# DLRM tower with CIN layers: staging space and schedule of the short-table split and the first one-hot build

A Trainium2 kernel in raw Bass, reviewed for correctness before it was run.

## The reference

~~~python
import numpy as np
import jax
import jax.numpy as jnp
def _softmax(x, axis=-1):
    return jax.nn.softmax(x, axis=axis)
def _gelu(x):
    return jax.nn.gelu(x, approximate=True)
def _silu(x):
    return jax.nn.silu(x)
def _sigmoid(x):
    return jax.nn.sigmoid(x)
def _layernorm(x, axis=-1, eps=1e-05):
    m = jnp.mean(x, axis=axis, keepdims=True)
    v = jnp.var(x, axis=axis, keepdims=True)
    return (x - m) / jnp.sqrt(v + eps)
def _scatter_add(tgt, idx, src, axis=0):
    return tgt.at[idx].add(src)
def _segment_sum(src, seg, n):
    return jax.ops.segment_sum(src, seg, n)
kernel_name = 'mk_dlrm_tower_d1_rec_r8_d1bef4'
def setup_inputs(seed: int=0):
    np.random.seed(seed)
    _w = jnp.asarray
    def _rec_inputs():
        import jax
        import jax.numpy as jnp
        _tk = jax.random.key(seed)
        dense_ctx = jax.random.normal(jax.random.fold_in(_tk, 190), (2048, 16), jnp.float32)
        ids = jnp.stack([jax.random.randint(jax.random.fold_in(_tk, 200 + f), (2048,), 0, v, jnp.int32) for f, v in enumerate([1250, 1250, 125000, 125000, 1000, 1250, 1250, 1000, 1250, 1000, 1250, 12500, 1250, 12500, 1250, 125000, 1250, 1250, 1250, 1000, 125000, 12500, 125000, 12500, 1000, 1250])], axis=1)
        tbl_0 = 0.05 * jax.random.normal(jax.random.fold_in(_tk, 500 + 0), (1250, 32), jnp.float32)
        tbl_1 = 0.05 * jax.random.normal(jax.random.fold_in(_tk, 500 + 1), (1250, 32), jnp.float32)
        tbl_2 = 0.05 * jax.random.normal(jax.random.fold_in(_tk, 500 + 2), (125000, 32), jnp.float32)
        tbl_3 = 0.05 * jax.random.normal(jax.random.fold_in(_tk, 500 + 3), (125000, 32), jnp.float32)
        tbl_4 = 0.05 * jax.random.normal(jax.random.fold_in(_tk, 500 + 4), (1000, 32), jnp.float32)
        tbl_5 = 0.05 * jax.random.normal(jax.random.fold_in(_tk, 500 + 5), (1250, 32), jnp.float32)
        tbl_6 = 0.05 * jax.random.normal(jax.random.fold_in(_tk, 500 + 6), (1250, 32), jnp.float32)
        tbl_7 = 0.05 * jax.random.normal(jax.random.fold_in(_tk, 500 + 7), (1000, 32), jnp.float32)
        tbl_8 = 0.05 * jax.random.normal(jax.random.fold_in(_tk, 500 + 8), (1250, 32), jnp.float32)
        tbl_9 = 0.05 * jax.random.normal(jax.random.fold_in(_tk, 500 + 9), (1000, 32), jnp.float32)
        tbl_10 = 0.05 * jax.random.normal(jax.random.fold_in(_tk, 500 + 10), (1250, 32), jnp.float32)
        tbl_11 = 0.05 * jax.random.normal(jax.random.fold_in(_tk, 500 + 11), (12500, 32), jnp.float32)
        tbl_12 = 0.05 * jax.random.normal(jax.random.fold_in(_tk, 500 + 12), (1250, 32), jnp.float32)
        tbl_13 = 0.05 * jax.random.normal(jax.random.fold_in(_tk, 500 + 13), (12500, 32), jnp.float32)
        tbl_14 = 0.05 * jax.random.normal(jax.random.fold_in(_tk, 500 + 14), (1250, 32), jnp.float32)
        tbl_15 = 0.05 * jax.random.normal(jax.random.fold_in(_tk, 500 + 15), (125000, 32), jnp.float32)
        tbl_16 = 0.05 * jax.random.normal(jax.random.fold_in(_tk, 500 + 16), (1250, 32), jnp.float32)
        tbl_17 = 0.05 * jax.random.normal(jax.random.fold_in(_tk, 500 + 17), (1250, 32), jnp.float32)
        tbl_18 = 0.05 * jax.random.normal(jax.random.fold_in(_tk, 500 + 18), (1250, 32), jnp.float32)
        tbl_19 = 0.05 * jax.random.normal(jax.random.fold_in(_tk, 500 + 19), (1000, 32), jnp.float32)
        tbl_20 = 0.05 * jax.random.normal(jax.random.fold_in(_tk, 500 + 20), (125000, 32), jnp.float32)
        tbl_21 = 0.05 * jax.random.normal(jax.random.fold_in(_tk, 500 + 21), (12500, 32), jnp.float32)
        tbl_22 = 0.05 * jax.random.normal(jax.random.fold_in(_tk, 500 + 22), (125000, 32), jnp.float32)
        tbl_23 = 0.05 * jax.random.normal(jax.random.fold_in(_tk, 500 + 23), (12500, 32), jnp.float32)
        tbl_24 = 0.05 * jax.random.normal(jax.random.fold_in(_tk, 500 + 24), (1000, 32), jnp.float32)
        tbl_25 = 0.05 * jax.random.normal(jax.random.fold_in(_tk, 500 + 25), (1250, 32), jnp.float32)
        _rk = jax.random.fold_in(_tk, 7)
        W_top1 = 0.0606339 * jax.random.normal(jax.random.fold_in(_tk, 801), (272, 512), jnp.float32)
        W_top2 = 0.0441942 * jax.random.normal(jax.random.fold_in(_tk, 802), (512, 256), jnp.float32)
        W_top3 = 0.0625 * jax.random.normal(jax.random.fold_in(_tk, 803), (256, 1), jnp.float32)
        b_top1 = jnp.zeros((512,), jnp.float32)
        b_top2 = jnp.zeros((256,), jnp.float32)
        return (dense_ctx, ids, tbl_0, tbl_1, tbl_2, tbl_3, tbl_4, tbl_5, tbl_6, tbl_7, tbl_8, tbl_9, tbl_10, tbl_11, tbl_12, tbl_13, tbl_14, tbl_15, tbl_16, tbl_17, tbl_18, tbl_19, tbl_20, tbl_21, tbl_22, tbl_23, tbl_24, tbl_25, W_top1, b_top1, W_top2, b_top2, W_top3)
    dense_ctx, ids, tbl_0, tbl_1, tbl_2, tbl_3, tbl_4, tbl_5, tbl_6, tbl_7, tbl_8, tbl_9, tbl_10, tbl_11, tbl_12, tbl_13, tbl_14, tbl_15, tbl_16, tbl_17, tbl_18, tbl_19, tbl_20, tbl_21, tbl_22, tbl_23, tbl_24, tbl_25, W_top1, b_top1, W_top2, b_top2, W_top3 = _rec_inputs()
    def _L0_rec_setup():
        import jax, jax.numpy as jnp
        import numpy as np
        M_FIELDS = 26
        H1 = 128
        H2 = 128
        BATCH = 256
        EMB_K = 32
        def _cin_layer(x_prev, x0, W, b):
            return jnp.einsum('bik,bjk,hij->bhk', x_prev, x0, W) + b[None, :, None]
        key = jax.random.key(seed)
        k0, k1, k2, k3, k4 = jax.random.split(key, 5)
        inputs = jax.random.normal(k0, (BATCH, M_FIELDS, EMB_K), dtype=jnp.float32)
        W1 = jax.random.normal(k1, (H1, M_FIELDS, M_FIELDS), dtype=jnp.float32) * 0.05
        b1 = jax.random.normal(k2, (H1,), dtype=jnp.float32) * 0.05
        W2 = jax.random.normal(k3, (H2, H1, M_FIELDS), dtype=jnp.float32) * 0.05
        b2 = jax.random.normal(k4, (H2,), dtype=jnp.float32) * 0.05
        return {'inputs': inputs, 'W1': W1, 'b1': b1, 'W2': W2, 'b2': b2}
    _L0_rec_all = _L0_rec_setup()
    _L0_rec_in = {k: v for k, v in _L0_rec_all.items() if k in ('W1', 'b1', 'W2', 'b2')}
    del _L0_rec_all
    return {'dense_ctx': dense_ctx, 'ids': ids, 'tbl_0': tbl_0, 'tbl_1': tbl_1, 'tbl_2': tbl_2, 'tbl_3': tbl_3, 'tbl_4': tbl_4, 'tbl_5': tbl_5, 'tbl_6': tbl_6, 'tbl_7': tbl_7, 'tbl_8': tbl_8, 'tbl_9': tbl_9, 'tbl_10': tbl_10, 'tbl_11': tbl_11, 'tbl_12': tbl_12, 'tbl_13': tbl_13, 'tbl_14': tbl_14, 'tbl_15': tbl_15, 'tbl_16': tbl_16, 'tbl_17': tbl_17, 'tbl_18': tbl_18, 'tbl_19': tbl_19, 'tbl_20': tbl_20, 'tbl_21': tbl_21, 'tbl_22': tbl_22, 'tbl_23': tbl_23, 'tbl_24': tbl_24, 'tbl_25': tbl_25, 'W_top1': W_top1, 'b_top1': b_top1, 'W_top2': W_top2, 'b_top2': b_top2, 'W_top3': W_top3, 'L0_rec_W1': _L0_rec_in['W1'], 'L0_rec_b1': _L0_rec_in['b1'], 'L0_rec_W2': _L0_rec_in['W2'], 'L0_rec_b2': _L0_rec_in['b2']}
def reference(dense_ctx, ids, tbl_0, tbl_1, tbl_2, tbl_3, tbl_4, tbl_5, tbl_6, tbl_7, tbl_8, tbl_9, tbl_10, tbl_11, tbl_12, tbl_13, tbl_14, tbl_15, tbl_16, tbl_17, tbl_18, tbl_19, tbl_20, tbl_21, tbl_22, tbl_23, tbl_24, tbl_25, W_top1, b_top1, W_top2, b_top2, W_top3, L0_rec_W1, L0_rec_b1, L0_rec_W2, L0_rec_b2):
    import jax
    import jax.numpy as jnp
    def _L0_rec_ref(inputs, W1, b1, W2, b2):
        import jax, jax.numpy as jnp
        import numpy as np
        M_FIELDS = 26
        H1 = 128
        H2 = 128
        BATCH = 256
        EMB_K = 32
        def _cin_layer(x_prev, x0, W, b):
            return jnp.einsum('bik,bjk,hij->bhk', x_prev, x0, W) + b[None, :, None]
        x1 = _cin_layer(inputs, inputs, W1, b1)
        x2 = _cin_layer(x1, inputs, W2, b2)
        res = jnp.concatenate([x1, x2], axis=1)
        return jnp.sum(res, axis=-1)
    e = jnp.stack([tbl_0[ids[:, 0]], tbl_1[ids[:, 1]], tbl_2[ids[:, 2]], tbl_3[ids[:, 3]], tbl_4[ids[:, 4]], tbl_5[ids[:, 5]], tbl_6[ids[:, 6]], tbl_7[ids[:, 7]], tbl_8[ids[:, 8]], tbl_9[ids[:, 9]], tbl_10[ids[:, 10]], tbl_11[ids[:, 11]], tbl_12[ids[:, 12]], tbl_13[ids[:, 13]], tbl_14[ids[:, 14]], tbl_15[ids[:, 15]], tbl_16[ids[:, 16]], tbl_17[ids[:, 17]], tbl_18[ids[:, 18]], tbl_19[ids[:, 19]], tbl_20[ids[:, 20]], tbl_21[ids[:, 21]], tbl_22[ids[:, 22]], tbl_23[ids[:, 23]], tbl_24[ids[:, 24]], tbl_25[ids[:, 25]]], axis=1)
    z = _L0_rec_ref(e, L0_rec_W1, L0_rec_b1, L0_rec_W2, L0_rec_b2)
    z = z.reshape(z.shape[0], -1)
    h = jnp.concatenate([z, dense_ctx], axis=1)
    h = jnp.maximum(h @ W_top1 + b_top1, 0.0)
    h = jnp.maximum(h @ W_top2 + b_top2, 0.0)
    y = h @ W_top3
    return y
_drawn_inputs = setup_inputs
def setup_inputs(seed=0):
    import zlib
    import numpy as np
    out = dict(_drawn_inputs(seed))
    spreads = {'b_top1': (0.0, 2.0), 'b_top2': (0.0, 0.8)}
    factors = {'tbl_0': 8.0,
     'tbl_1': 8.0,
     'tbl_2': 8.0,
     'tbl_3': 8.0,
     'tbl_4': 8.0,
     'tbl_5': 8.0,
     'tbl_6': 8.0,
     'tbl_7': 8.0,
     'tbl_8': 8.0,
     'tbl_9': 8.0,
     'tbl_10': 8.0,
     'tbl_11': 8.0,
     'tbl_12': 8.0,
     'tbl_13': 8.0,
     'tbl_14': 8.0,
     'tbl_15': 8.0,
     'tbl_16': 8.0,
     'tbl_17': 8.0,
     'tbl_18': 8.0,
     'tbl_19': 8.0,
     'tbl_20': 8.0,
     'tbl_21': 7.662,
     'tbl_22': 8.0,
     'tbl_23': 8.0,
     'tbl_24': 8.0,
     'tbl_25': 8.0,
     'L0_rec_W1': 8.0,
     'L0_rec_W2': 4.091,
     'dense_ctx': 5.559}
    for name, (base, spread) in spreads.items():
        noise = np.random.default_rng([zlib.crc32(name.encode()), seed]).standard_normal(out[name].shape)
        drawn = base * np.exp(spread * noise) if base else spread * noise
        out[name] = jnp.asarray(drawn.astype(out[name].dtype))
    for name, factor in factors.items():
        out[name] = (out[name] * factor).astype(out[name].dtype)
    return out
~~~

## The kernel before

This version passed the check below.

Parts that the change does not touch are left out, as marked.

~~~python
from contextlib import ExitStack
import concourse.bass as bass
from concourse import mybir
fp32 = mybir.dt.float32
int32 = mybir.dt.int32
bf16 = mybir.dt.bfloat16
fp32r = mybir.dt.float32r
ALU = mybir.AluOpType
ACT = mybir.ActivationFunctionType
NP = 128
B, F, K = 2048, 26, 32
H = 128
ND = 16
N1, N2 = 512, 256
TILES = B // NP
Q = NP // K
GROUPS = NP // Q
HALF = GROUPS // 2
UNIT = 2
UNITS = GROUPS // UNIT
BANK = 512
HF = F // 2
def tri(r):
    return r * (r + 1) // 2
NPAIR = tri(HF)
CONST = NPAIR
FIELD0 = 96
ROWS = FIELD0 + HF
ONE = F
TS = F + 1
LOW = 64
UPPER = CONST + 1 - LOW
SMALL = 7
TALL = 10
P28, N28 = 0, HF - 1
NU_LAST, MU_SMALL, MU_TALL = 0, 1, 1 + SMALL
P1, N1S = P28 + N28, 4
CROSS = [(0, 4), (4, 7), (7, 10), (10, 13)]
ONE_UPPER = [(1, 3), (2, 3)]
NPACK = P1 + N1S
KP = 96 + UPPER
V_ONE, V_P1 = 0, 1
V_OTHER = V_P1 + N1S
V_OWN = V_OTHER + HF
V_P28 = V_OWN + HF - SMALL
NV = V_P28 + N28
PARTS = 3
SHORTS = 3
def short_fields(rows):
    return sorted(sorted(range(F), key=lambda f: rows[f])[:SHORTS])
def build(nc, dense_ctx, ids, short_ids, tables, W_top1, b_top1, W_top2, b_top2, W_top3, W1, b1, W2, b2, out):
    ctx = ExitStack()
    with ctx:
        def sb(name, shape, dt=fp32):
            return ctx.enter_context(nc.sbuf_tensor(name, shape, dt))
        def sem(name):
            return ctx.enter_context(nc.semaphore(name))
        SHORT = short_fields([table.shape[0] for table in tables])
        SHORT_ROWS = tables[SHORT[0]].shape[0]
        assert all(tables[f].shape[0] == SHORT_ROWS for f in SHORT)
        CHUNK = max(n for n in range(1, NP + 1) if SHORT_ROWS % n == 0)
        CHUNKS = SHORT_ROWS // CHUNK
        idx = [sb(f"idx{n}", [NP, F], int32) for n in range(2)]
        emb = [sb(f"emb{n}", [NP, F * K]) for n in range(2)]
        embT = [sb(f"embT{n}", [NP, F * GROUPS]) for n in range(2)]
        diag = sb("diag", [NP, GROUPS, Q, F + 1])
        PAIRS_SIZE, PACK_SIZE = 2 * HALF * 2 * ROWS, 2 * NPACK * NP
        work = sb("work", [NP, PAIRS_SIZE + PACK_SIZE])
        pairs = work[:, 0:PAIRS_SIZE].rearrange("p (n g c x) -> p n g c x", n=2, g=HALF, c=2)
        packs = work[:, PAIRS_SIZE:PAIRS_SIZE + PACK_SIZE].rearrange("p (n s b) -> p n s b", n=2, s=NPACK)
        t_area = sb("t_area", [NP, 2 * 2 * TS * NP])
        tsum = t_area[:, :].rearrange("p (n s b) -> p n s b", n=2, s=2 * TS)
        v = sb("v", [NP, NV, H])
        ident = sb("ident", [NP, NP])
        top1_hi, top1_lo = (sb(f"top1_{part}", [NP, 2, N1], fp32r) for part in ("hi", "lo"))
        top1d = sb("top1d", [3 * K, N1 + N2], fp32r)
        top2_hi, top2_lo = (sb(f"top2_{part}", [NP, N1 // NP, N2], fp32r) for part in ("hi", "lo"))
        top3 = sb("top3", [NP, N2])
        b2k = sb("b2k", [NP, 1])
        denseT = sb("denseT", [3 * K, B], fp32r)
        z_hi, z_lo = (sb(f"z_{part}", [NP, 2, 2, NP], fp32r) for part in ("hi", "lo"))
        h1_hi, h1_lo = (sb(f"h1_{part}", [NP, 2, N1], fp32r) for part in ("hi", "lo"))
        y = sb("y", [NP, TILES])
        yT = sb("yT", [TILES, NP])[:, :]
        zero = sb("zero", [NP, 1])
        table_parts = sb("table_parts", [CHUNK, SHORTS, CHUNKS, PARTS, K], bf16)
        ids_all = sb("ids_all", [CHUNK, SHORTS, NP], int32)
        ids_left = sb("ids_left", [CHUNK, SHORTS, NP], bf16)
        onehot = sb("onehot", [CHUNK, CHUNKS, SHORTS, NP], bf16)
        first_row_int, first_row = sb("first_row_int", [NP, 1], int32), sb("first_row", [NP, 1])
        moved = work[:, 0:F * F * HF].rearrange("p (c x y z) -> p c x y z", c=2, x=HF, y=F)
        assert F * F * HF <= PAIRS_SIZE + PACK_SIZE
        T_SIZE = 2 * TS * NP
        cut = [0, 0]
        def part_of_tsum(n, size):
            cut[n] += size
            assert cut[n] <= T_SIZE
            return t_area[:, n * T_SIZE + cut[n] - size:n * T_SIZE + cut[n]]
        w2raw = part_of_tsum(0, H * F).rearrange("p (i m) -> p i m", m=F)
        w1raw = part_of_tsum(0, F * F).rearrange("p (r c) -> p r c", c=F)
        w2T = part_of_tsum(1, F * H).rearrange("p (m h) -> p m h", h=H)
        w1p = part_of_tsum(1, 2 * (NPAIR + 1)).rearrange("p (c x) -> p c x", c=2)
        w1s = [part_of_tsum(1, F * HF).rearrange("p (y z) -> p y z", y=F) for c in range(2)]
        top1_raw = part_of_tsum(0, 2 * N1).rearrange("p (a n) -> p a n", a=2)
        extra0 = sb("extra0", [NP, F, NPAIR])
        raw_tables, raw_left = (extra0[0:CHUNK, :, :].rearrange("p y x -> p (y x)")[:, n * SHORTS * CHUNKS * K:(n + 1) * SHORTS * CHUNKS * K]
                                .rearrange("p (j c k) -> p j c k", j=SHORTS, c=CHUNKS) for n in range(2))
        extra = [extra0[:, :, :], part_of_tsum(1, F * NPAIR).rearrange("p (y x) -> p y x", y=F)]
        dense, dense_hi, dense_lo = (v[:, s:s + TILES * K // H, :].rearrange("p s (t c) -> p (s t) c", c=K)
                                     for s in (0, 4, 8))
        top_raw = v[0:3 * K, 12:12 + (N1 + N2) // H, :].rearrange("p s h -> p (s h)")
        assert 12 + (N1 + N2) // H <= V_OWN
        assert F * F * HF <= PAIRS_SIZE + PACK_SIZE // 2
        top2_raw = packs[:, 1, 0:8, :].rearrange("p (a s) b -> p a (s b)", a=N1 // NP)
        dense_hiT, dense_loT = (packs[:, 1, s:s + TILES * K // NP, :].rearrange("p s (t c) -> p (s t) c", c=K)
                                for s in (8, 12))
        psum = ctx.enter_context(nc.psum_tensor("psum", [NP, 8, BANK], fp32))
        T_BANKS = 3
        z_ps, h2_ps, rows_ps = (psum[:, n, :] for n in (3, 6, 7))
        yT_ps = rows_ps
        h1_ps = psum[:, 4:6, :].rearrange("p c (a n b) -> p (c a) n b", n=2, b=NP)
        w1_in, w2_in, b1_in, b2_in = sem("w1_in"), sem("w2_in"), sem("b1_in"), sem("b2_in")
        dense_in, top_in = sem("dense_in"), sem("top_in")
        idx_in = [sem(f"idx_in{n}") for n in range(2)]
        gathered = [[sem(f"gathered{n}_{c}") for c in range(2)] for n in range(2)]
        short_in = sem("short_in")
        ids_in = sem("ids_in")
        rows_known = sem("rows_known")
        left_ready = sem("left_ready")
        onehot_ready = sem("onehot_ready")
        rows_full, rows_ready = sem("rows_full"), sem("rows_ready")
        ident_zero, ident_ready = sem("ident_zero"), sem("ident_ready")
        zero_ready, diag_zero = sem("zero_ready"), sem("diag_zero")
        dense_pad = sem("dense_pad")
        dense_ready = sem("dense_ready")
        dve_own = sem("dve_own")
        sym_ready = sem("sym_ready")
        prep_full = sem("prep_full")
        prep_out = sem("prep_out")
        extra_ready = sem("extra_ready")
        consts_ready = sem("consts_ready")
        embT_ready, diag_ready = sem("embT_ready"), sem("diag_ready")
        pairs_ready = sem("pairs_ready")
        pieces_out, packs_ready = sem("pieces_out"), sem("packs_ready")
        t_full, t_out = sem("t_full"), sem("t_out")
        z_full, z_out = sem("z_full"), sem("z_out")
        h1_full, h1_out = sem("h1_full"), sem("h1_out")
        top1_in, top1_ready = sem("top1_in"), sem("top1_ready")
        top2_in, top2_ready = sem("top2_in"), sem("top2_ready")
        z_lo_ready = sem("z_lo_ready")
        h1_lo_ready = sem("h1_lo_ready")
        h2_full, y_ready = sem("h2_full"), sem("y_ready")
        yT_full, yT_ready = sem("yT_full"), sem("yT_ready")
        stored = sem("stored")
        def rows_in(i, n, c):
            short = sum(f // HF == c for f in SHORT)
            return 16 * (HF - short) * (i + 1) + (16 * short if n == 0 else 0)
        w2T_jobs = [range(m, min(m + 4, F)) for m in range(0, F, 4)]
        v_jobs = [([("one", c, 0, CONST + 1 - c) for c in range(2)],
                   [(c, 1, 0, LOW, LOW * c, V_ONE) for c in range(2)]
                   + [(c, 1, LOW, CONST + 1 - c, 32 * ONE_UPPER[c][0], V_P1 + ONE_UPPER[c][1]) for c in range(2)])]
        for j, (lo, hi) in enumerate(CROSS):
            v_jobs.append(([("cross", 0, nu, HF) for nu in range(lo, hi)], [(0, hi - lo, 0, HF, 32 * j, V_P1)]))
        JOBS_W1 = len(v_jobs)
        for c in range(2):
            for lo in range(0, HF, 4):
                hi = min(lo + 4, HF)
                at = (32 * 2 * c, V_P28 + lo) if lo < N28 else (32 * (2 * c + 1), V_P28 + NU_LAST)
                v_jobs.append(([("other", c, nu, CONST + 1) for nu in range(lo, hi)],
                               [(0, hi - lo, 0, LOW, LOW * c, V_OTHER + lo), (0, hi - lo, LOW, CONST + 1, *at)]))
            for lo in range(0, HF, 4):
                moves = []
                for mu in range(lo, min(lo + 4, HF)):
                    rows = tri(mu + 1)
                    if mu < SMALL:
                        moves.append((mu - lo, 1, 0, rows, 32 * (2 * c + 1), V_P28 + MU_SMALL + mu))
                        continue
                    moves.append((mu - lo, 1, 0, min(rows, LOW), LOW * c, V_OWN + mu - SMALL))
                    if mu >= TALL:
                        moves.append((mu - lo, 1, LOW, rows, 32 * (2 * c + 1), V_P28 + MU_TALL + mu - TALL))
                v_jobs.append(([("own", c, mu, tri(mu + 1)) for mu in range(lo, min(lo + 4, HF))], moves))
        AFTER_W2T = len(w2T_jobs)
        AFTER_MOVED = AFTER_W2T + F
        AFTER_V0 = AFTER_MOVED + (JOBS_W1 + len(v_jobs)) // 2
        PREPS = AFTER_MOVED + len(v_jobs)
        def prep_bank(n):
            return psum[:, 4 + n % 4, :]
        block = ctx.enter_context(nc.Block())
        @block.sync
        def _(eng):
            def load_idx(t, n):
                eng.dma_start(idx[n][:, :], ids[bass.ts(t, NP), :]).then_inc(idx_in[n], 16)
            def load_ids_all(t):
                src = short_ids[:, bass.ts(t, NP)].rearrange("(o j) b -> o j b", o=1)
                eng.dma_start(ids_all[:, :, :], src.broadcast_to([CHUNK, SHORTS, NP])).then_inc(ids_in, 16)
            load_idx(0, 0)
            load_idx(1, 1)
            eng.dma_start(w2raw.rearrange("p i m -> p (i m)"), W2.rearrange("h i m -> h (i m)")).then_inc(w2_in, 16)
            eng.dma_start(w1raw.rearrange("p r c -> p (r c)"), W1.rearrange("h r c -> h (r c)")).then_inc(w1_in, 16)
            for j in range(SHORTS):
                eng.dma_start(raw_tables[:, j].rearrange("p c k -> p (c k)"),
                              tables[SHORT[j]].rearrange("(p c) k -> p (c k)", c=CHUNKS)).then_inc(short_in, 16)
            load_ids_all(1)
            for c in range(2):
# ... lines 205 to 211 left out
                eng.dma_start(top_raw[at + ND:at + ND + 1, N1:N1 + N2], b_top2.rearrange("(o n) -> o n", o=1)).then_inc(top_in, 16)
                eng.dma_start(top_raw[at + ND:at + ND + 1, 0:N1], b_top1.rearrange("(o n) -> o n", o=1)).then_inc(top_in, 16)
            eng.dma_start(top3[:, :], W_top3.rearrange("n o -> o n").broadcast_to([NP, N2])).then_inc(top_in, 16)
            eng.dma_start(top2_raw, W_top2.rearrange("(a p) n -> p a n", p=NP)).then_inc(top2_in, 16)
            def next_ids(i, n):
                t = 2 * i + n
                eng.wait_ge(embT_ready, 2 * t - 2)
                load_idx(t, n)
                load_ids_all(t)
            with eng.Fori(1, TILES // 2) as i:
                for n in range(2):
                    next_ids(i, n)
            eng.wait_ge(yT_ready, 1)
            eng.dma_start(out.rearrange("(t p) o -> t (p o)", p=NP), yT).then_inc(stored, 16)
            eng.wait_ge(stored, 16)
        LOADS_TOP = 10
        @block.gpsimd
        def _(eng):
            eng.memset(ident[:, :], 0.0).then_inc(ident_zero, 1)
            eng.wait_ge(ident_zero, 1)
            eng.affine_select(out=ident[:, :], in_=ident[:, :], compare_op=ALU.not_equal, fill=1.0, base=0,
                              pattern=[[-1, NP]], channel_multiplier=1).then_inc(ident_ready, 1)
            eng.iota(first_row_int[:, :], pattern=[[0, 1]], base=0, channel_multiplier=CHUNKS).then_inc(rows_known, 1)
            def gather(i, n):
                eng.wait_ge(idx_in[n], 16 * i + 16)
                eng.nop(nofuse=True)
                for f in range(F):
                    if f in SHORT and not (isinstance(i, int) and 2 * i + n == 0):
                        continue
                    eng.indirect_dma_start(
                        emb[n][:, f * K:(f + 1) * K], None, tables[f],
                        bass.IndirectOffsetOnAxis(ap=idx[n][:, f:f + 1], axis=0),
                    ).then_inc(gathered[n][f // HF], 16)
            gather(0, 0)
            gather(0, 1)
            with eng.Fori(1, TILES // 2) as i:
                for n in range(2):
                    eng.wait_ge(embT_ready, 2 * (2 * i + n - 1))
                    gather(i, n)
        @block.vector
        def _(eng):
            own = 0
            nc.vector.memset(zero[:, :], 0.0).then_inc(zero_ready, 1)
            nc.vector.memset(top_raw[:, :], 0.0)
            nc.vector.memset(dense, 1.0).then_inc(dense_pad, 1)
            eng.wait_ge(w1_in, 16)
            diagonal = w1raw.rearrange("p r c -> p (r c)")[:, 0:F * F:F + 1]
            nc.vector.tensor_scalar(diagonal, diagonal, 0.5, None, ALU.mult).then_inc(dve_own, 1)
            own += 1
            eng.wait_ge(dve_own, own)
            w1t = w1raw.rearrange("p r c -> p c r")
            for c in range(2):
                mine = slice(HF * c, HF * c + HF)
                for o in range(2):
                    rows = slice(HF * (c ^ o), HF * (c ^ o) + HF)
                    nc.vector.tensor_tensor(w1s[c][:, HF * o:HF * o + HF, :], w1raw[:, rows, mine],
                                            w1t[:, rows, mine], ALU.add)
                for r in range(HF):
                    rows, cols = HF * c + r, slice(HF * c, HF * c + r + 1)
                    last = nc.vector.tensor_tensor(w1p[:, c, tri(r):tri(r) + r + 1], w1raw[:, rows, cols],
                                                   w1t[:, rows, cols], ALU.add)
            last.then_inc(sym_ready, 1)
            eng.wait_ge(diag_zero, 1)
            for q in range(Q):
                part = slice(K * q, K * q + K)
                nc.vector.memset(diag[part, :, q, ONE], 1.0)
            eng.wait_ge(dense_in, 16)
            nc.vector.tensor_copy(dense_hi.bitcast(fp32r), dense).then_inc(dve_own, 1)
            own += 1
            eng.wait_ge(dve_own, own)
            nc.vector.tensor_tensor(dense_lo, dense, dense_hi, ALU.subtract)
            nc.vector.transpose(dense_hiT.rearrange("p t c -> p (t c)"), dense_hi.rearrange("p t c -> p (t c)"))\
                .then_inc(dve_own, 1)
            own += 1
            eng.wait_ge(dve_own, own)
            nc.vector.transpose(dense_loT.rearrange("p t c -> p (t c)"), dense_lo.rearrange("p t c -> p (t c)"))\
                .then_inc(dve_own, 1)
            own += 1
            eng.wait_ge(dve_own, own)
            eng.wait_ge(top_in, 16 * LOADS_TOP)
            nc.vector.tensor_copy(top1d[:, :], top_raw[:, :]).then_inc(dve_own, 1)
            own += 1
            eng.wait_ge(dve_own, own)
            nc.vector.tensor_tensor(top1d[K:2 * K, :], top_raw[K:2 * K, :], top1d[K:2 * K, :].bitcast(fp32), ALU.subtract)
            nc.vector.memset(v[:, V_P1:V_P1 + N1S, :], 0.0)
            nc.vector.memset(v[:, V_OWN:NV, :], 0.0)
            eng.wait_ge(b2_in, 16)
            nc.vector.tensor_scalar(b2k[:, :], b2k[:, :], float(K), None, ALU.mult).then_inc(consts_ready, 1)
            eng.wait_ge(rows_known, 1)
            nc.vector.tensor_copy(first_row[:, :], first_row_int[:, :])
            eng.wait_ge(short_in, 16 * SHORTS)
            rest = raw_tables
            for part in range(PARTS):
                nc.vector.tensor_copy(table_parts[:, :, :, part, :], rest).then_inc(dve_own, 1)
                own += 1
                eng.wait_ge(dve_own, own)
                if part + 1 < PARTS:
                    nc.vector.tensor_tensor(raw_left, rest, table_parts[:, :, :, part, :], ALU.subtract).then_inc(dve_own, 1)
                    own += 1
                    eng.wait_ge(dve_own, own)
                    rest = raw_left
            def make_onehot(t):
                eng.wait_ge(ids_in, 16 * t)
                nc.vector.tensor_scalar(ids_left[:, :, :], ids_all[:, :, :], first_row[0:CHUNK, 0:1], None,
                                        ALU.subtract).then_inc(left_ready, 1)
                eng.wait_ge(left_ready, t)
                for c in range(CHUNKS):
                    last = nc.vector.tensor_scalar(onehot[:, c], ids_left[:, :, :], float(c), None, ALU.is_equal)
                last.then_inc(onehot_ready, 1)
            def make_rows(t, n):
                eng.wait_ge(rows_full, t)
                for j, f in enumerate(SHORT):
                    last = nc.vector.tensor_reduce(
                        emb[n][:, f * K:f * K + K],
                        rows_ps[:, j * PARTS * K:(j + 1) * PARTS * K].rearrange("p (a k) -> p k a", a=PARTS),
                        mybir.AxisListType.X, ALU.add)
                last.then_inc(rows_ready, 1)
            make_onehot(1)
            for c in range(2):
                eng.wait_ge(prep_out, AFTER_W2T + HF * (c + 1))
                for x in range(HF):
                    halves = moved[:, c, x, x:F, x]
                    last = nc.vector.tensor_scalar(halves, halves, 0.5, None, ALU.mult)
                last.then_inc(dve_own, 1)
                own += 1
                eng.wait_ge(dve_own, own)
                by_x = moved[:, c].rearrange("p x y z -> p y z x")
                for r in range(HF):
                    at = tri(r)
                    nc.vector.memset(extra[c][:, r, at + r:at + r + 1], 0.0)
                    last = nc.vector.tensor_tensor(extra[c][:, r + 1:F, at:at + r + 1], moved[:, c, r, r + 1:F, 0:r + 1],
                                                   by_x[:, r + 1:F, r, 0:r + 1], ALU.add)
                    if r:
                        last = nc.vector.tensor_copy(extra[c][:, r, at:at + r], by_x[:, r, r, 0:r])
                last.then_inc(extra_ready, 1)
            eng.wait_ge(extra_ready, 2)
            nc.vector.memset(pairs[:, :, :, 0, CONST:FIELD0], 1.0)
            nc.vector.memset(pairs[:, :, :, 1, CONST:ROWS], 1.0)
            own_top1, own_top2, own_zeros = own + 1, own + 2, own + 3
            def split_top1():
                eng.wait_ge(top1_in, 16)
                nc.vector.tensor_copy(top1_hi[:, :, :], top1_raw).then_inc(dve_own, 1)
                eng.wait_ge(dve_own, own_top1)
                nc.vector.tensor_tensor(top1_lo[:, :, :], top1_raw, top1_hi[:, :, :].bitcast(fp32), ALU.subtract)\
                    .then_inc(top1_ready, 1)
            def split_top2():
                eng.wait_ge(top2_in, 16)
                nc.vector.tensor_copy(top2_hi[:, :, :], top2_raw).then_inc(dve_own, 1)
                eng.wait_ge(dve_own, own_top2)
                nc.vector.tensor_tensor(top2_lo[:, :, :], top2_raw, top2_hi[:, :, :].bitcast(fp32), ALU.subtract)\
                    .then_inc(top2_ready, 1)
            def zero_packs(n):
                nc.vector.memset(packs[:, n, :, :], 0.0).then_inc(dve_own, 1)
                eng.wait_ge(dve_own, own_zeros + n)
            def lay_out_dense(at, src):
                dst = denseT[at:at + K, :].rearrange("p (t q g) -> p q t g", q=Q, g=GROUPS)
                for q in range(Q):
                    last = nc.vector.tensor_copy(dst[:, q], src[K * q:K * q + K, :, :])
                last.then_inc(dense_ready, 1)
            def pack(t, n):
                if not (isinstance(t, int) and t < 2):
                    eng.wait_ge(z_full, t - 1)
                eng.wait_ge(t_out, UNITS * t + UNITS)
                for c in range(2):
                    first, second = 32 * 2 * c, 32 * (2 * c + 1)
                    own_at, other_at = c * TS + c * HF, c * TS + (1 - c) * HF
                    upper = slice(LOW, LOW + UPPER)
                    nc.vector.tensor_copy(packs[first:first + UPPER, n, P28:P28 + N28, :],
                                          tsum[upper, n, other_at:other_at + N28, :])
                    nc.vector.tensor_copy(packs[second:second + UPPER, n, P28 + NU_LAST, :],
                                          tsum[upper, n, other_at + N28, :])
                    nc.vector.tensor_copy(packs[second:second + tri(SMALL), n, P28 + MU_SMALL:P28 + MU_SMALL + SMALL, :],
                                          tsum[0:tri(SMALL), n, own_at:own_at + SMALL, :])
                    nc.vector.tensor_copy(packs[second:second + UPPER, n, P28 + MU_TALL:P28 + MU_TALL + HF - TALL, :],
                                          tsum[upper, n, own_at + TALL:own_at + HF, :])
                    quadrant, slot = ONE_UPPER[c]
                    nc.vector.tensor_copy(packs[32 * quadrant:32 * quadrant + UPPER, n, P1 + slot, :],
                                          tsum[upper, n, c * TS + ONE, :])
                for j, (lo, hi) in enumerate(CROSS):
                    last = nc.vector.tensor_copy(packs[32 * j:32 * j + HF, n, P1:P1 + hi - lo, :],
                                                 tsum[FIELD0:ROWS, n, HF + lo:HF + hi, :])
                last.then_inc(pieces_out, 1)
                eng.wait_ge(pieces_out, t + 1)
                for dst, src, count in ((HF, TS, HF), (SMALL, TS + HF + SMALL, HF - SMALL), (ONE, TS + ONE, 1)):
                    last = nc.vector.tensor_copy(tsum[LOW:2 * LOW, n, dst:dst + count, :],
                                                 tsum[0:LOW, n, src:src + count, :])
                last.then_inc(packs_ready, 1)
            def z_low(t, n):
                eng.wait_ge(z_out, t + 1)
                nc.vector.tensor_tensor(z_lo[:, 0, n, :], z_ps[:, 0:NP], z_hi[:, 0, n, :].bitcast(fp32), ALU.subtract)
                nc.vector.scalar_tensor_tensor(z_lo[:, 1, n, :], z_ps[:, NP:2 * NP], b2k[:, 0:1],
                                               z_hi[:, 1, n, :].bitcast(fp32), ALU.add, ALU.subtract)\
                    .then_inc(z_lo_ready, 1)
            def h1_low(t, n):
                eng.wait_ge(h1_out, t + 1)
                nc.vector.scalar_tensor_tensor(h1_lo[:, n, :].rearrange("p (a b) -> p a b", b=NP), h1_ps[:, :, n, :], 0.0,
                                               h1_hi[:, n, :].bitcast(fp32).rearrange("p (a b) -> p a b", b=NP),
                                               ALU.max, ALU.subtract).then_inc(h1_lo_ready, 1)
            def make_y(t):
                eng.wait_ge(h2_full, t + 1)
                nc.vector.scalar_tensor_tensor(h2_ps[:, 0:N2], h2_ps[:, 0:N2], 0.0, top3[:, :], ALU.max, ALU.mult,
                                               accum_out=y[:, bass.ds(t, 1)]).then_inc(y_ready, 1)
            def tile(t, i, n):
                if not (isinstance(t, int) and t < 1):
                    eng.wait_ge(rows_ready, t)
                e = embT[n][:, :].rearrange("p (m g) -> p g m", g=GROUPS)
                for c in range(2):
                    eng.wait_ge(gathered[n][c], rows_in(i, n, c))
                    if c == 0 and not (isinstance(t, int) and t < 2):
                        eng.wait_ge(diag_ready, 2 * t - 2)
                    nc.vector.transpose(embT[n][:, c * HF * K:(c + 1) * HF * K], emb[n][:, c * HF * K:(c + 1) * HF * K])\
                        .then_inc(embT_ready, 1)
                eng.wait_ge(embT_ready, 2 * t + 2)
                for half in range(2):
                    if not (isinstance(t, int) and t < 1):
                        eng.wait_ge(t_full, UNITS * t - UNITS + (UNITS // 2) * (half + 1))
                    g = slice(HALF * half, HALF * half + HALF)
                    for c in range(2):
                        for r in range(HF):
                            f = HF * c + r
                            last = nc.vector.tensor_tensor(pairs[:, half, :, c, tri(r):tri(r) + r + 1], e[:, g, HF * c:f + 1],
                                                           e[:, g, f:f + 1].broadcast_to([NP, HALF, r + 1]), ALU.mult)
                        if c == 0:
                            nc.vector.tensor_copy(pairs[:, half, :, 0, FIELD0:ROWS], e[:, g, 0:HF])
                        else:
                            last.then_inc(pairs_ready, 1)
                known = isinstance(t, int)
                if known and t == 0:
                    split_top1()
                    split_top2()
                    zero_packs(0)
                    for at, src in ((0, dense_hiT), (K, dense_hiT), (2 * K, dense_loT)):
                        lay_out_dense(at, src)
                if not known or t >= 2:
                    z_low(t - 2, n)
                if not known or t >= 4:
                    make_y(t - 4)
                if not known or t >= 1:
                    pack(t - 1, 1 - n)
                if known and t == 1:
                    eng.wait_ge(top2_ready, 1)
                    eng.wait_ge(dense_ready, 3)
                    zero_packs(1)
                if not known or t >= 3:
                    h1_low(t - 3, 1 - n)
                if not isinstance(t, int) or t + 1 < TILES:
                    make_rows(t + 1, 1 - n)
                if not isinstance(t, int) or t + 2 < TILES:
                    make_onehot(t + 2)
            for t in range(4):
                tile(t, t // 2, t % 2)
            with eng.Fori(2, TILES // 2 - 1) as i:
                for n in range(2):
                    tile(2 * i + n, i, n)
            for t in range(TILES - 2, TILES):
                tile(t, t // 2, t % 2)
            pack(TILES - 1, 1)
            make_y(TILES - 4)
            h1_low(TILES - 3, 1)
            z_low(TILES - 2, 0)
            make_y(TILES - 3)
            z_low(TILES - 1, 1)
            for t in range(TILES - 2, TILES):
                h1_low(t, t % 2)
            for t in range(TILES - 2, TILES):
                make_y(t)
            eng.wait_ge(yT_full, 1)
            nc.vector.tensor_copy(yT, yT_ps[0:TILES, 0:NP]).then_inc(yT_ready, 1)
        @block.scalar
        def _(eng):
            eng.wait_ge(zero_ready, 1)
            nc.scalar.copy(diag[:, :, :, :].rearrange("p g q m -> p (g q m)"),
                           zero[:, :].broadcast_to([NP, GROUPS * Q * (F + 1)])).then_inc(diag_zero, 1)
            for n, ms in enumerate(w2T_jobs):
                eng.wait_ge(prep_full, n + 1)
                nc.scalar.copy(w2T[:, ms[0]:ms[-1] + 1, :].rearrange("p m h -> p (m h)"),
                               prep_bank(n)[:, 0:len(ms) * H]).then_inc(prep_out, 1)
            for x in range(F):
                n = AFTER_W2T + x
                eng.wait_ge(prep_full, n + 1)
                nc.scalar.copy(moved[:, x // HF, x % HF, x % HF:F, :].rearrange("p y z -> p (y z)"),
                               prep_bank(n)[:, 0:(F - x % HF) * HF]).then_inc(prep_out, 1)
            def v_out(lo, hi):
                for n in range(lo, hi):
                    eng.wait_ge(prep_full, n + 1)
                    for a, count, row, end, at, s in v_jobs[n - AFTER_MOVED][1]:
                        last = nc.scalar.copy(v[at:at + end - row, s:s + count, :],
                                              prep_bank(n)[row:end, a * H:(a + count) * H].rearrange("p (s h) -> p s h", h=H))
                    last.then_inc(prep_out, 1)
            def fill_diag(t, n, half, quadrants=range(Q)):
                eng.wait_ge(embT_ready, 2 * t + 2)
                if not (isinstance(t, int) and t < 1):
                    eng.wait_ge(t_full, UNITS * t - UNITS + (UNITS // 2) * (half + 1))
                g = slice(HALF * half, HALF * half + HALF)
                for q in quadrants:
                    part = slice(K * q, K * q + K)
                    last = nc.scalar.copy(diag[part, g, q, 0:F],
                                          embT[n][part, :].rearrange("p (m g) -> p g m", g=GROUPS)[:, g, :])
                if Q - 1 in quadrants:
                    last.then_inc(diag_ready, 1)
            def unit_out(t, n, u):
                if u == 0 and isinstance(t, int) and t == 0:
                    eng.wait_ge(top1_ready, 1)
                if u == 0 and not (isinstance(t, int) and t < 2):
                    eng.wait_ge(z_full, t - 1)
                    eng.wait_ge(packs_ready, t - 1)
                eng.wait_ge(t_full, UNITS * t + u + 1)
                src = psum[0:ROWS, u % T_BANKS, :].rearrange("p (b c) -> p b c", b=UNIT)
                src = src[:, :, 0:Q * 2 * TS].rearrange("p g (q s) -> p g q s", q=Q)
                dst = tsum[0:ROWS, n].rearrange("p s (q g) -> p g q s", q=Q)[:, UNIT * u:UNIT * u + UNIT]
                nc.scalar.copy(dst, src).then_inc(t_out, 1)
            def z_move(t, i, n):
                if not (isinstance(i, int) and i < 1):
                    eng.wait_ge(h1_full, i)
                eng.wait_ge(z_full, t + 1)
                nc.scalar.copy(z_hi[:, 0, n, :], z_ps[:, 0:NP])
                nc.scalar.activation(z_hi[:, 1, n, :], z_ps[:, NP:2 * NP], ACT.Identity, bias=b2k[:, 0:1]).then_inc(z_out, 1)
# ... lines 529 to 572 left out
        def _(eng):
# ... lines 574 to 590 left out
            def make_v():
                eng.wait_ge(b1_in, 32)
                for n, (columns, _) in enumerate(v_jobs, AFTER_MOVED):
# ... lines 594 to 598 left out
                    for a, (what, c, third, rows) in enumerate(columns):
# ... lines 600 to 604 left out
                        else:
                            y_local = third + HF * (what == "other")
                            m = HF * c + third if what == "own" else HF * (1 - c) + third
                            nc.tensor.matmul(dst, w1p[:, c, 0:rows], w2T[:, m, :], start=True, stop=False)
                            pr = min(rows, NPAIR)
# ... lines 610 to 647 left out
            def short_rows(t):
# ... lines 649 to 651 left out
                else:
                    eng.wait_ge(rows_ready, t - 1)
                for j in range(SHORTS):
                    for c in range(CHUNKS):
                        last = nc.tensor.matmul(rows_ps[:, j * PARTS * K:(j + 1) * PARTS * K], onehot[:, c, j, :],
                                                table_parts[:, j, c].rearrange("p a k -> p (a k)"),
                                                start=(c == 0), stop=(c == CHUNKS - 1))
                last.then_inc(rows_full, 1)
            def layer1(i):
# ... lines 661 to 721 left out
def kernel(**inputs):
# ... lines 723 to 727 left out
    def dram(name):
        a = np.ascontiguousarray(inputs[name])
        arrays[f"in_{name}"] = a
        return nc.dram_tensor(f"in_{name}", a.shape, mybir.dt.from_np(a.dtype), kind="ExternalInput").ap()
    out = nc.dram_tensor("out_y", (B, 1), fp32, kind="ExternalOutput").ap()
# ... lines 733 to 740 left out
~~~

## The change

The three shortest embedding tables are looked up by one-hot matmuls, which need each table split into three bf16 parts. This version takes that split and the first one-hot build out of the Vector preparation and runs them inside tile 0, after its pair products, so that the CIN weight preparation and the first tile start sooner. The raw tables and the remainder move from `extra0` to unused space in the first half of `t_area`, which is not overwritten until `top1_ready`. The `dve_own` targets are renumbered to match the new order.

~~~diff
--- before.py
+++ after.py
@@ -102,10 +102,10 @@
         w1p = part_of_tsum(1, 2 * (NPAIR + 1)).rearrange("p (c x) -> p c x", c=2)
         w1s = [part_of_tsum(1, F * HF).rearrange("p (y z) -> p y z", y=F) for c in range(2)]
         top1_raw = part_of_tsum(0, 2 * N1).rearrange("p (a n) -> p a n", a=2)
         extra0 = sb("extra0", [NP, F, NPAIR])
-        raw_tables, raw_left = (extra0[0:CHUNK, :, :].rearrange("p y x -> p (y x)")[:, n * SHORTS * CHUNKS * K:(n + 1) * SHORTS * CHUNKS * K]
-                                .rearrange("p (j c k) -> p j c k", j=SHORTS, c=CHUNKS) for n in range(2))
+        raw_tables, raw_left = (part_of_tsum(0, SHORTS * CHUNKS * K)[0:CHUNK, :].rearrange("p (j c k) -> p j c k", j=SHORTS, c=CHUNKS)
+                                for n in range(2))
         extra = [extra0[:, :, :], part_of_tsum(1, F * NPAIR).rearrange("p (y x) -> p y x", y=F)]
         dense, dense_hi, dense_lo = (v[:, s:s + TILES * K // H, :].rearrange("p s (t c) -> p (s t) c", c=K)
                                      for s in (0, 4, 8))
         top_raw = v[0:3 * K, 12:12 + (N1 + N2) // H, :].rearrange("p s h -> p (s h)")
@@ -296,21 +296,8 @@
             nc.vector.memset(v[:, V_P1:V_P1 + N1S, :], 0.0)
             nc.vector.memset(v[:, V_OWN:NV, :], 0.0)
             eng.wait_ge(b2_in, 16)
             nc.vector.tensor_scalar(b2k[:, :], b2k[:, :], float(K), None, ALU.mult).then_inc(consts_ready, 1)
-            eng.wait_ge(rows_known, 1)
-            nc.vector.tensor_copy(first_row[:, :], first_row_int[:, :])
-            eng.wait_ge(short_in, 16 * SHORTS)
-            rest = raw_tables
-            for part in range(PARTS):
-                nc.vector.tensor_copy(table_parts[:, :, :, part, :], rest).then_inc(dve_own, 1)
-                own += 1
-                eng.wait_ge(dve_own, own)
-                if part + 1 < PARTS:
-                    nc.vector.tensor_tensor(raw_left, rest, table_parts[:, :, :, part, :], ALU.subtract).then_inc(dve_own, 1)
-                    own += 1
-                    eng.wait_ge(dve_own, own)
-                    rest = raw_left
             def make_onehot(t):
                 eng.wait_ge(ids_in, 16 * t)
                 nc.vector.tensor_scalar(ids_left[:, :, :], ids_all[:, :, :], first_row[0:CHUNK, 0:1], None,
                                         ALU.subtract).then_inc(left_ready, 1)
@@ -325,9 +312,8 @@
                         emb[n][:, f * K:f * K + K],
                         rows_ps[:, j * PARTS * K:(j + 1) * PARTS * K].rearrange("p (a k) -> p k a", a=PARTS),
                         mybir.AxisListType.X, ALU.add)
                 last.then_inc(rows_ready, 1)
-            make_onehot(1)
             for c in range(2):
                 eng.wait_ge(prep_out, AFTER_W2T + HF * (c + 1))
                 for x in range(HF):
                     halves = moved[:, c, x, x:F, x]
@@ -346,9 +332,25 @@
                 last.then_inc(extra_ready, 1)
             eng.wait_ge(extra_ready, 2)
             nc.vector.memset(pairs[:, :, :, 0, CONST:FIELD0], 1.0)
             nc.vector.memset(pairs[:, :, :, 1, CONST:ROWS], 1.0)
-            own_top1, own_top2, own_zeros = own + 1, own + 2, own + 3
+            own_split = own
+            own_top1, own_top2, own_zeros = (own + 2 * PARTS - 1 + n for n in (1, 2, 3))
+            def split_tables():
+                steps = own_split
+                eng.wait_ge(rows_known, 1)
+                nc.vector.tensor_copy(first_row[:, :], first_row_int[:, :])
+                eng.wait_ge(short_in, 16 * SHORTS)
+                rest = raw_tables
+                for part in range(PARTS):
+                    nc.vector.tensor_copy(table_parts[:, :, :, part, :], rest).then_inc(dve_own, 1)
+                    steps += 1
+                    eng.wait_ge(dve_own, steps)
+                    if part + 1 < PARTS:
+                        nc.vector.tensor_tensor(raw_left, rest, table_parts[:, :, :, part, :], ALU.subtract).then_inc(dve_own, 1)
+                        steps += 1
+                        eng.wait_ge(dve_own, steps)
+                        rest = raw_left
             def split_top1():
                 eng.wait_ge(top1_in, 16)
                 nc.vector.tensor_copy(top1_hi[:, :, :], top1_raw).then_inc(dve_own, 1)
                 eng.wait_ge(dve_own, own_top1)
@@ -436,8 +438,10 @@
                         else:
                             last.then_inc(pairs_ready, 1)
                 known = isinstance(t, int)
                 if known and t == 0:
+                    split_tables()
+                    make_onehot(1)
                     split_top1()
                     split_top2()
                     zero_packs(0)
                     for at, src in ((0, dense_hiT), (K, dense_hiT), (2 * K, dense_loT)):
~~~

## The check

The check is the build for the chip, then a run in the instruction-level simulator with its race detector on. The run must end, and the outputs must be finite and agree with the reference within bounds. The ways it can end:

A. it passes
B. a data race: two accesses to the same memory (SBUF, PSUM or DRAM) that nothing orders, a PSUM bank conflict among them
C. a semaphore race: a wait that different increments can meet, or an increment or clear that is not ordered with a wait and can change what the wait sees
D. deadlock or hang: instructions wait on each other for ever, whether the build finds the cycle, the simulator stops, or the run times out
E. NaN or inf turns up in an output or on the way
F. wrong values: finite, but they differ from the reference by more than the check allows
G. a read of memory that was never written or still holds another tile's data, or an access out of bounds
H. the build refuses the kernel: no space, an operand or instruction that the hardware rules do not allow, or a check of the builder such as low-precision accumulation
I. the chip stops the program with an error

## The review, before the run

**Staging space: safe.**
- `T_SIZE` is 2·27·128 = 6912 floats. The first half already holds 3328 (`w2raw`), 676 (`w1raw`) and 1024 (`top1_raw`), 5028 in all.
- With `SHORT_ROWS` 1000, `CHUNK` is 125 and `CHUNKS` is 8, so each new piece takes 3·8·32 = 768. The total is 6564, which fits and overlaps no other piece.

**Reuse of that space as `tsum[.., 0]`: safe.**
- The first writer is ACT's `unit_out(0, 0, 0)`, which waits `eng.wait_ge(top1_ready, 1)`.
- `split_top1()` now follows `split_tables()`, whose last read of `raw_left` is closed by a `dve_own` wait. The table DMAs are closed by `eng.wait_ge(short_in, 16 * SHORTS)`.

**`extra0`: safe.** It no longer has an earlier tenant. Its twin `extra[1]` never held raw tables, so the split did not supply any bytes that the weight matmuls read.

**`dve_own`: safe.**
- `split_tables` makes 3 copies and 2 subtractions, 5 = `2 * PARTS - 1`.
- The next targets are own+6 and own+7 for the top splits, then own+8 and own+9 for `zero_packs`. These match the actual increments.

**Deadlock: none seen.** Before `split_tables`, DVE in tile 0 waits only for the gathers and its own `embT_ready`. The `t_full` wait is skipped at t = 0. `rows_ps` is bank 7, shared with the prep banks, so `short_rows(1)` should come after the preps. That call is not shown.

**`ids_all`: not safe.** There is one buffer and one semaphore, `ids_in`, for all tiles. Sync refills the buffer in `next_ids`:

`eng.wait_ge(embT_ready, 2 * t - 2)` then `load_idx(t, n)` and `load_ids_all(t)`.

For t = 2 that wait is `embT_ready >= 2`, which the two transposes of tile 0 satisfy. Nothing else holds the refill back.

In the old order `make_onehot(1)` ran before tile 0. Its `left_ready` wait therefore came before those transposes, and `embT_ready >= 2` implied that tile 1's ids had been read.

Now tile 0 performs both transposes first, raising `embT_ready` to 2. It then does 52 pair multiplies, then `split_tables()`, and only then `make_onehot(1)`. The refill for tile 2 is released at the transposes, while `ids_all` still holds the unread ids of tile 1.

The pair multiplies and the table split take many microseconds. The refill takes only a few, so the overwrite is the likely interleaving and not a remote one.

Accesses to `ids_all` are unordered:
- The DMA write for tile 2 and the DVE read in `make_onehot(1)`.
- Likely also the DMA write for tile 2 and the DMA write for tile 1. No engine has waited on `ids_in` when the second is issued. Issuing both from Sync does not help by itself, since the Trainium skill's page "DMA: Bandwidth & Descriptors" says that two DMAs on one queue are not ordered.

The semaphore suffers too. `eng.wait_ge(ids_in, 16 * t)` with t = 1 can now be met while both loads have incremented it, so 16 no longer identifies the first load. Without a detector, tile 1's short fields would take tile 2's ids and give wrong finite values.

Later tiles keep the old protection. `make_onehot(t+2)` at the end of tile t precedes the transposes of tile t+1, which release `load_ids_all(t+3)`. Only the first one-hot build lost its place ahead of the transposes.

`idx[n]` is unaffected, because its refill still follows the gathers through the transposes.

**Numerics and dtypes:** the split arithmetic, the one-hot comparison and the row sum are unchanged.

**Least trust:** `make_onehot(1)` inside `tile(0)`, against `load_ids_all(2)` released by `embT_ready >= 2`. The memory conflict arises when the second load writes, before DVE reaches its `ids_in` wait, so a data race is likelier to be reported than a semaphore race. A repair is to make the refill wait on `left_ready >= t - 1`, or to keep `make_onehot(1)` before tile 0.

Chances: A 4%, B 68%, C 19%, D 2%, E 0.5%, F 4%, G 1%, H 1%, I 0.5%.

Forecast: B.

## The result

The version failed with a semaphore race.

~~~text
SemaphoreRace: DVE (I-684) waits for semaphore $113 ids_in >= 16, which can be met by SP (I-59) (incremented it to 16) and also by SP (I-98) (incremented it to 32): on hardware the wait may pass after either.
~~~

## The repair

A later version passed the same check. Against the failing version:

~~~diff
--- before.py
+++ after.py
@@ -433,20 +433,18 @@
                             f = HF * c + r
                             last = nc.vector.tensor_tensor(pairs[:, half, :, c, tri(r):tri(r) + r + 1], e[:, g, HF * c:f + 1],
                                                            e[:, g, f:f + 1].broadcast_to([NP, HALF, r + 1]), ALU.mult)
                         if c == 0:
                             nc.vector.tensor_copy(pairs[:, half, :, 0, FIELD0:ROWS], e[:, g, 0:HF])
                         else:
                             last.then_inc(pairs_ready, 1)
                 known = isinstance(t, int)
                 if known and t == 0:
-                    split_tables()
-                    make_onehot(1)
                     split_top1()
                     split_top2()
                     zero_packs(0)
                     for at, src in ((0, dense_hiT), (K, dense_hiT), (2 * K, dense_loT)):
                         lay_out_dense(at, src)
                 if not known or t >= 2:
                     z_low(t - 2, n)
                 if not known or t >= 4:
                     make_y(t - 4)
@@ -456,18 +454,20 @@
                     eng.wait_ge(top2_ready, 1)
                     eng.wait_ge(dense_ready, 3)
                     zero_packs(1)
                 if not known or t >= 3:
                     h1_low(t - 3, 1 - n)
                 if not isinstance(t, int) or t + 1 < TILES:
                     make_rows(t + 1, 1 - n)
                 if not isinstance(t, int) or t + 2 < TILES:
                     make_onehot(t + 2)
+            split_tables()
+            make_onehot(1)
             for t in range(4):
                 tile(t, t // 2, t % 2)
             with eng.Fori(2, TILES // 2 - 1) as i:
                 for n in range(2):
                     tile(2 * i + n, i, n)
             for t in range(TILES - 2, TILES):
                 tile(t, t // 2, t % 2)
             pack(TILES - 1, 1)
             make_y(TILES - 4)
~~~

## Which parts matter

Each of these was run through the same check:

- only the part of the repair at lines 442 to 443 (from `split_tables()`) of the failing version: deadlocked ("DeadlockException: Deadlock detected! / simulate(): machine quiescent with 17 timeline(s) still parked — deadlock: /   core 0 I-1674: parked on SemWait { wait: SyncWait { sync_type: semaphore, id: 143, ant_name: Some("top1_ready"), wait_mode: sem_ge_imm, wait_value: Some(1), wait_reg: None }, receive_overhead_ns: 4 }")
- only the part of the repair at lines 465 to 465 (from `for t in range(4):`) of the failing version: failed with a data race ("RaceCondition: Single-core race (core 0) / READ(table_parts) without proper synchronization with prior op WRITE(table_parts) which is DVE instruction #224, but this READ is only synchronized with DVE instructions through #168. / Prior Instruction I-697 : DVE TensorCopy wait:S[short_in]>=48 out=[dt.bfloat16@table_parts_set:[[2304, 125], [96, 24], [1, 32]]] in=[dt.float32@t_area_set+5028:[[13824, 125], [1, 768]]]  update:S[dve_own]++1")

## Why

**The fault.** `ids_all` is one buffer, and `ids_in` is its one semaphore for all tiles. Sync issues `load_ids_all(1)` in its preamble, which brings `ids_in` to 16. The next load is `load_ids_all(2)`, from `next_ids` with t = 2, behind this wait:

`eng.wait_ge(embT_ready, 2 * t - 2)`

For t = 2 that means `embT_ready` >= 2. The two transposes of tile 0 supply it.

In the passing version `make_onehot(1)` stood before tile 0. DVE passed `eng.wait_ge(left_ready, t)` before it issued those transposes, so `embT_ready` >= 2 proved that tile 1's ids had been read. In the printed code that program order was the only thing holding the refill back until the read.

The change puts `split_tables()` and `make_onehot(1)` inside `tile(0)`, after the transposes and the pair products. DVE now raises `embT_ready` to 2 first and reaches `eng.wait_ge(ids_in, 16 * t)` with t = 1 much later. Nothing orders that wait against the second load. A wait for 16 can then be met by the increment to 16 or by the one to 32, which is the message: SP I-59 and SP I-98 against DVE I-684.

**What the repair does.** It moves both calls back in front of `for t in range(4):`. The chain is closed again: ids read, `left_ready`, tile 0's transposes, `embT_ready` >= 2, refill. This is a real ordering of the refill after the read, so it cures the fault and does not merely quiet the checker.

`make_onehot(1)` is the call that matters for the race. `split_tables()` comes along because it computes `first_row`, which `make_onehot` subtracts; at least that copy has to precede `make_onehot(1)`. The staging space in `t_area` and the `dve_own` numbering stay as in the failing version and passed, so they are not at fault.

**The parts.** The repair is a move, and each half alone breaks something else.

- Deletion alone: the five `dve_own` increments of `split_tables` vanish, but `own_top1` is still own + 6. In `split_top1` DVE copies, raising `dve_own` to own + 1, and then waits for own + 6. In the printed code only DVE increments `dve_own`. The subtraction that raises `top1_ready` comes after that wait in DVE's code, so it never runs. A wait for `top1_ready` >= 1, as in ACT's `unit_out` at tile 0, parks for ever, as printed.
- Insertion alone: the split runs twice. Counting DVE's compute instructions from 1, 151 precede the inserted calls. The first split takes 152 to 157 and `make_onehot(1)` takes 158 to 166. Tile 0's transposes are 167 and 168, its other 54 operations end at 222, and the second `first_row` copy is 223. So #224 is the first `table_parts` copy of the second split, and #168 is the transpose behind the `embT_ready` wait. The following subtraction waits for own_split + 1 on `dve_own`, which the first split already met, so that wait does not cover #224. This subtraction fits the unnamed READ, though the message does not say which engine reads.

**Not settled.** The read of `ids_all` stands behind the wait, so the check on the wait comes before it. Why no conflict between the two loads into `ids_all` was printed first is not shown. Moving `make_onehot(1)` and the `first_row` copy alone, with the rest of the split left in tile 0, was not run.

## On a chip

It would probably do harm: the refill is released at tile 0's transposes, long before DVE reads `ids_all`, so tile 1's short fields could be looked up with tile 2's ids, giving finite wrong values. This rests on the code and on the Trainium skill's page "DMA: Bandwidth & Descriptors", which says that with two DMAs in flight on one semaphore a wait can pass on the other's increments; no run above shows the values.

## The review in hindsight

The review found the cause exactly: `load_ids_all(2)` released by `embT_ready >= 2` before `make_onehot(1)` has read. It even wrote that the wait with t = 1 "can now be met while both loads have incremented it". It then chose B at 68% over C at 19%.

The step that went wrong was: "The memory conflict arises when the second load writes, before DVE reaches its `ids_in` wait, so a data race is likelier to be reported than a semaphore race." For the pair of refill and read this does not hold. In `make_onehot` the `ids_in` wait comes before the instruction that reads `ids_all`, so the ambiguous wait is met before the read can conflict. Of the two pairs that the review names, only the two loads come before that wait. The review assumed the checker would flag that pair, and no such report was printed.

Its second suggested repair, to keep `make_onehot(1)` before tile 0, matches the one that passed, though the `first_row` copy in `split_tables()` must move with it; the passing version moved the whole call. The first, a refill wait on `left_ready >= t - 1`, was not run. The arithmetic on space and on `dve_own` held up.

## What to carry to other kernels

When a call is moved later on an engine, list every semaphore that the engine raises between the old place and the new, and ask what other engines took those increments to prove. Here `embT_ready` served as the proof that `ids_all` had been read, although no semaphore of the read itself gated the refill. Where one semaphore counts successive loads into one buffer, check that each load is held back until the wait for the previous count has passed and the previous data has been read; without the first, the wait itself can be ambiguous and may be reported before any memory conflict.
